# A change to a kernel

A Trainium2 kernel in raw Bass. Each change is traced through the code before it is run; then its result is given, and at the end why.

## The inputs

From the reference program:

~~~python
kernel_name = 'mk_perceiver_d1_seqx_r2_e246e9'
~~~

The reference program's inputs, by name, type and shape:

~~~text
x: float32 [8, 64, 512]
ctx_1024: float32 [8, 1601, 512]
L0_xattn_Wq: float32 [512, 512]
L0_xattn_bq: float32 [512]
L0_xattn_Wk: float32 [512, 512]
L0_xattn_bk: float32 [512]
L0_xattn_Wv: float32 [512, 512]
L0_xattn_bv: float32 [512]
L0_xattn_Wo: float32 [512, 512]
L0_xattn_bo: float32 [512]
L0_attn_Wk: float32 [512, 64]
L0_attn_Wv: float32 [512, 64]
L0_attn_Wq: float32 [8, 512, 64]
L0_attn_Wp: float32 [512, 512]
L0_attn_bp: float32 [512]
L0_ffn_rW: float32 [512, 8]
L0_ffn_rb: float32 [8]
L0_ffn_W1: float32 [8, 512, 2048]
L0_ffn_b1: float32 [8, 2048]
L0_ffn_W2: float32 [8, 2048, 512]
L0_ffn_b2: float32 [8, 512]
L0_ffn_sW1: float32 [2, 512, 2048]
L0_ffn_sb1: float32 [2, 2048]
L0_ffn_sW2: float32 [2, 2048, 512]
L0_ffn_sb2: float32 [2, 512]
~~~

## The kernel

This version passes the check below. Parts that the changes do not touch are left out, as marked.

~~~python
from contextlib import ExitStack
import concourse.bass as bass
from concourse import mybir
F32 = mybir.dt.float32
F32R = mybir.dt.float32r
BF16 = mybir.dt.bfloat16
U32 = mybir.dt.uint32
I32 = mybir.dt.int32
ALU = mybir.AluOpType
ACT = mybir.ActivationFunctionType
AX = mybir.AxisListType
P = 128
D = 512
NB = 8
# ... lines 15 to 23 left out
PER_BATCH = 3
NPART = PER_BATCH * NB
PER = 13
NCH = PER * NB
# ... lines 28 to 32 left out
NSLOT = NCH + 2 * NSH + 1
ROUTE = NCH + 15
PLACE = ROUTE + 2
STEPS = ((0, "w"), (2, "turn"), (3, "q"), (4, "kv"), (5, "sc"), (8, "pt"), (11, "pr"), (13, "t3"), (14, "g"))
# ... lines 37 to 43 stand in the diff
def first(i):
    return PER * (i // 3) + 4 * (i % 3)
def is_tail(n):
    return n % PER == PER - 1
def tokens(n):
    return TAIL if is_tail(n) else P
def place(n):
    b, j = divmod(n, PER)
    return 3 * b + j // 4, j % 4
def part_of(slot):
    b, r = divmod(slot, PER)
    i = PER_BATCH * b + min(r // 4, PER_BATCH - 1)
    return i, slot - first(i)
def products(slot):
    if slot >= NCH:
        return []
    i, d = part_of(slot)
    if i == NPART - 1:
        v, k = ((0, 3), (3, 5), (5, 6), (6, 7), (7, 7))[d], (0, 0)
    elif i % PER_BATCH == PER_BATCH - 1:
        v, k = ((0, 3), (3, 6), (6, 7), (7, 7), (7, 7))[d], ((0, 0), (0, 0), (0, 2), (2, 4), (4, 7))[d]
    else:
        v, k = ((0, 4), (4, 7), (7, 7), (7, 7))[d], ((0, 0), (0, 0), (0, 4), (4, 7))[d]
# ... lines 67 to 72 stand in the diff
def finished(slot):
    den, nrm = [], []
    for b in range(NB):
        lag = slot - PER * b - (PER - 1)
        last = b == NB - 1
        if lag == (2 if last else 3):
            den.append(b)
            if last:
                nrm.append((b, 0, 4))
        if lag == 4 and not last:
# ... lines 83 to 94 left out
def tile(slot, d):
    return next((t for t in range(4) if slot_of(t, d) == slot), None)
def norm(l, t):
    return t if l == 0 else 4 + 2 * t + l - 1
def group(slot):
    if not 0 <= slot < NCH or slot % PER % 2:
        return ()
    return (slot, slot + 1) if slot % PER < PER - 1 else (slot,)
def group_of(n):
    return group(n) or group(n - 1)
def group_before(slot):
    if slot == NCH:
        return group(NCH - 1)
    if not group(slot) or slot == 0:
        return ()
    return group(slot - 2) or group(slot - 1)
# ... lines 111 to 123 left out
def build(nc, x, ctx, tails, wq, bq, wk, bk, wv, bv, wo, bo, ak, av, aq, ap_, abp, rw, rb,
          w1, b1, w2, b2, out):
    st = ExitStack()
    with st:
        def sb(name, shape, dt=F32):
            return st.enter_context(nc.sbuf_tensor(name, shape, dt))
        bank = [st.enter_context(nc.psum_tensor(f"bank{i}", [P, 512], F32)) for i in range(2)]
        sc = st.enter_context(nc.psum_tensor("sc", [P, 4, 512], F32))
        bank += [sc[:, i, :] for i in range(4)]
        bank += [st.enter_context(nc.psum_tensor(f"bank{i}", [P, 512], F32)) for i in range(6, 8)]
# ... lines 134 to 137 left out
        xres = sb("xres", [P, 4, D])
# ... lines 139 to 151 left out
        bkt = sb("bkt", [P, 4])
        bvt = sb("bvt", [P, 4, 64])
        bot = sb("bot", [P, D])
# ... lines 155 to 208 left out
        bkd = sb("bkd", [P, 2])
# ... lines 210 to 212 left out
        def sb1(name, shape, dt=F32):
            return part1.enter_context(nc.sbuf_tensor(name, shape, dt))
        wkh = sb1("wkh", [P, PROD, 2, 256], F32R)
        with ExitStack() as over:
            wks = over.enter_context(nc.sbuf_tensor("wks", [P, PROD, 2, 256], F32))
        wkl = sb1("wkl", [P, PROD, 2, 256], F32R)
        wvh = sb1("wvh", [P, PROD, 2, 256], F32R)
# ... lines 220 to 308 left out
        use = {u: n for n, u in enumerate(uses)}
# ... lines 310 to 313 left out
        def read_of(*what):
            return bank_read[use[what] % 3]
        def reads_up_to(u):
            return sum(uses[m][0] != "up" for m in range(u % 3, u + 1, 3))
        def wait_read(e, *what):
            e.wait_ge(read_of(*what), reads_up_to(use[what]))
# ... lines 320 to 350 left out
        def result(kind, t, f):
            if kind == "k":
                return kk[:, 2 * f:2 * f + 2, 256 * t:256 * t + 256]
            return va[:, 2 * t:2 * t + 2, 256 * f:256 * f + 256]
        def bank_of(kind, i, j):
            return pj_of(kind, i, j)[:].rearrange("p (a n) -> p a n", a=2)
# ... lines 357 to 365 left out
        def sync(e):
# ... lines 367 to 390 left out
            def store_values(j):
                wait_read(e, "vt", j)
                if j == 4:
                    e.dma_start(vtail[:, 64, :], pT[0:8, :]).then_inc(s["vt_out"], 16)
                else:
                    for r in range(2):
                        e.dma_start(vtail[2 * j + r, 0:64, :], va[64 * r:64 * r + 64, j, :]).then_inc(s["vt_out"], 16)
            def load_tail(b):
                if b:
                    e.wait_ge(s["s_pe"], PER * b)
                e.dma_start(ktb[:, :, :].rearrange("p g n -> p (g n)"),
                            ktail[:, 4 * TAIL * b:4 * TAIL * (b + 1)]).then_inc(s["kt_in"], 16)
            def load_tail_values(b):
                if b:
                    e.wait_ge(s["p_pe"], PER * b)
# ... lines 406 to 412 left out
            e.wait_ge(s["cl_pool"], PROD)
            load_ctx(1)
            e.wait_ge(s["kt_out"], 16)
            e.wait_ge(s["vt_out"], 144)
            e.wait_ge(s["q_pe"], 4)
            e.dma_start(wot[:], wo).then_inc(s["wo_in"], 16)
            for n in range(NCH):
# ... lines 420 to 427 left out
                for i in range(2, NPART):
                    if first(i - 2) + 3 == n:
                        e.wait_ge(s["cl_pool"], PROD * i)
# ... lines 431 to 439 left out
                if n == NCH - 6:
                    e.wait_ge(s["cl_pool"], PROD * NPART)
                    load_shared(0)
                    e.wait_ge(s["v_pe"], PROD * (NPART - 1))
                    load_shared(1)
                    e.wait_ge(s["k_pe"], PROD * NPART)
# ... lines 446 to 467 left out
            e.wait_ge(s["s_pe"], NCH - 1)
            load_shared(5)
            e.wait_ge(s["v_pe"], PROD * NPART)
            for n in range(3, 5):
                load_shared(n)
            e.wait_ge(s["p_pe"], NCH)
# ... lines 474 to 510 left out
            for t in range(4):
                e.wait_ge(s["sum_dve"], t + 1)
                e.dma_start(out[t], xres[:, t, :]).then_inc(s["out_in"], 16)
            e.wait_ge(s["out_in"], 64)
        def pool(e):
# ... lines 516 to 544 left out
            def context_lo(i, j):
# ... lines 546 to 550 left out
                e.tensor_tensor(block_lo(i, j), block_raw(i, j), block_hi(i, j).bitcast(F32),
                                ALU.subtract).then_inc(s["cl_pool"], 1)
            def weight_sums(kind, w, n):
# ... lines 554 to 556 left out
                if n == 0:
                    for h in range(2):
                        e.wait_ge((wk_in, wv_in)[kind][h], 16)
                    e.tensor_tensor(out, weight_raw(w, 0, 1), weight_raw(w, 0, 0), ALU.subtract).then_inc(s["wsum_pool"], 1)
                elif n == 1:
                    e.wait_ge(s["wsum_pool"], count)
                    e.tensor_tensor(out, weight_raw(w, 1, 1), sums_[:, 4, :, :], ALU.subtract).then_inc(s["wsum_pool"], 1)
                elif n == 2:
                    e.tensor_tensor(out, weight_raw(w, 1, 1), weight_raw(w, 0, 1), ALU.subtract).then_inc(s["wsum_pool"], 1)
                else:
# ... lines 567 to 571 left out
                    e.tensor_tensor(out, weight_raw(w, 1, 0), sums_[:, 5, :, :], ALU.subtract).then_inc(s["wsum_pool"], 1)
            def weight_lo(kind, hi, lo, n):
                p_ = (6, 4, 5, 1)[n]
                e.wait_ge(s["wsh_act"], 4 * kind + n + 1)
                if n == 2:
                    e.wait_ge(s["wsum_pool"], SUMMED.index((kind, 3)) + 1)
                e.tensor_tensor(lo[:, p_, :, :], (wks, wvs)[kind][:, p_, :, :], hi[:, p_, :, :].bitcast(F32),
                                ALU.subtract).then_inc(s["wsl_pool"], 1)
            def sums(n):
                kn, w, y = tokens(n), n % TR, (n // PER) % 2
                e.wait_ge(s["f_dve"], 2 * n + 2)
                if n:
                    e.wait_ge(s["da_pool"], n)
                if n % PER == 0:
                    if n >= 2 * PER:
                        e.wait_ge(s["d_pe"], n // PER - 1)
                    else:
                        e.wait_ge(s["q_pe"], 4)
                    e.tensor_copy(dacc[0:kn, y, :], tt[0:kn, w, :]).then_inc(s["da_pool"], 1)
                else:
                    e.tensor_tensor(dacc[0:kn, y, :], dacc[0:kn, y, :], tt[0:kn, w, :],
                                    ALU.add).then_inc(s["da_pool"], 1)
            def biased(t):
                wait_rows(e, 1, t)
                e.tensor_tensor(xres[:, t, :], xres[:, t, :], bpt[:], ALU.add).then_inc(s["bp_pool"], 1)
            def rows(l, t):
                e.wait_ge(s["rstd_act"], 2 * norm(l, t) + 2)
                if l == 1 and t:
                    e.wait_ge(s["rows_in"], 16 * t)
                e.tensor_scalar(xa[:], xres[:, t, :], mv[:, t, 0:1], rstd[:, t:t + 1], ALU.subtract,
                                ALU.mult).then_inc(s["xa_pool"], 1)
            def attention_scaled(t):
                e.wait_ge(s["nrm_dve"], t + 1)
                e.tensor_tensor(smv, smv, rs[:].unsqueeze(2).to_broadcast([P, 8, 64]), ALU.mult).then_inc(s["nm_pool"], 1)
            def split_lo(t):
                c = slice(P * (t % 2), P * (t % 2) + P)
                e.wait_ge(s["xh_act"], t + 1)
                e.tensor_tensor(xl[t // 2][:, :, c], xaT[:], xh[t // 2][:, :, c].bitcast(F32),
                                ALU.subtract).then_inc(s["xl_pool"], 1)
            def output_weights_lo(t, what):
                e.wait_ge(s["woh_act"], 2 * t + what + 1)
                e.tensor_tensor(wol[:], wqt[:], woh[:].bitcast(F32), ALU.subtract).then_inc(s["wol_pool"], 1)
            def query_weights_lo(h):
                c = slice(2 * h, 2 * h + 2)
# ... lines 616 to 621 stand in the diff
                weight_sums(1, wvt, n)
# ... lines 623 to 632 stand in the diff
            weight_sums(1, wvt, 3)
            for j in STARTED:
                context_lo(0, j)
# ... lines 636 to 655 stand in the diff
                    if halved(n - 1, what) is not None:
                        output_weights_lo(halved(n - 1, what), what)
            biased(3)
            e.wait_ge(s["wo_pe"], 4)
# ... lines 660 to 696 left out
        def pe(e):
# ... lines 698 to 733 left out
            def tail_values(j):
                dst, kn = take("vt", j), (8 if j == 4 else P)
                col = 260 * (j // 2) + P * (j % 2)
                if j < 3:
                    e.wait_ge(s["kt_dve"], (10, 12, 8)[j])
                if j == 4:
                    e.wait_ge(s["tl_dve"], 3)
                for c in range(4):
                    if j == 0 and c % 2 == 0:
                        e.wait_ge(s["wvl_dve"], c // 2 + 1)
                    for x_, (a, b) in enumerate(three):
                        m = e.matmul(dst[0:kn, :], (ceh, cel)[a][:, c, :] if j == 4 else
                                     (tail_hi, tail_lo)[a][:, c, col:col + P],
                                     (wvh, wvl)[b][:, 2 * (c // 2):2 * (c // 2) + 2, c % 2, :],
                                     start=(c == 0 and x_ == 0), stop=(c == 3 and x_ == 2))
                m.then_inc(s["vt_pe"], 1)
            def product(kind, i, j):
# ... lines 751 to 755 left out
                for a in range(2):
                    r, k_ = slice(P * a, P * a + P), 0
                    for c in range(2):
                        for x_, y in three:
                            w, x = (wkh, wkl, wvh, wvl)[(0 if kind == "k" else 2) + x_], (block_hi, block_lo)[y](i, j)
# ... lines 761 to 765 left out
                                             start=(k_ == 0), stop=(k_ == 5))
                            k_ += 1
                m.then_inc(s["k_pe" if kind == "k" else "v_pe"], 1)
            def scores(n):
# ... lines 770 to 776 stand in the diff
                    e.wait_ge(s["kt_in"], 16 * (b + 1))
                elif k % 2 == 0:
                    wait_read(e, "k", i, (4, 6)[k // 2])
                for g in range(4):
                    for h in range(4):
                        r = slice(32 * h, 32 * h + 32)
                        key = ktb[r, g, :] if is_tail(n) else kk[r, g, k * P:k * P + P]
                        m = e.matmul(sc[0:kn, h, c0 + 64 * g:c0 + 64 * g + 64], key, qc[r, g, 64 * b:64 * b + 64],
                                     start=True, stop=True)
                m.then_inc(s["s_pe"], 1)
            def weighted(n):
                kn, b = tokens(n), n // PER
                head, tail = n % PER == 0, n % PER == PER - 1
                if tail:
                    e.wait_ge(s["vt_in"], 16 * (b + 1))
                else:
                    i, k = place(n)
                    wait_read(e, "v", i, (4, 6)[k // 2])
                e.wait_ge(s["f_dve"], 2 * n + 2)
                if head and b:
                    e.wait_ge(s["un_dve"], b)
                for g in range(4):
                    for h in range(4):
                        value = vat[0:kn, P * g + 32 * h:P * g + 32 * h + 32] if tail else \
                            va[:, place(n)[1], P * g + 32 * h:P * g + 32 * h + 32]
                        m = e.matmul(pob[32 * h:32 * h + 32, 64 * g:64 * g + 64], value,
                                     tt[0:kn, n % TR, 256 * h + 64 * g:256 * h + 64 * g + 64],
                                     start=(head and g == 0), stop=(tail and g == 3), skip_group_check=True)
                m.then_inc(s["p_pe"], 1)
            def denominators(b):
                dst = take("d", b)
                e.wait_ge(s["da_pool"], PER * b + PER)
# ... lines 809 to 864 left out
            def self_keys(t):
                dst = take("kv", t)
                if t == 0:
                    e.wait_ge(s["small_in"], 224)
# ... lines 869 to 917 left out
            def queries(g):
# ... lines 919 to 926 left out
                m.then_inc(s["q_pe"], 1)
# ... lines 928 to 941 left out
            def shared_up(s_):
# ... lines 943 to 948 left out
                elif s_ < 4:
                    e.wait_ge(s["f_dve"], 2 * NCH)
# ... lines 951 to 965 left out
            def shared_down(s_):
# ... lines 967 to 971 left out
                if s_ == 0:
                    e.wait_ge(s["f_dve"], 2 * NCH)
# ... lines 974 to 1006 left out
            def turn_fetched(k):
# ... lines 1008 to 1014 left out
                for c in range(4):
                    m = e.transpose(bank[3 if k else 1][:, P * c:P * c + P], xr[:, k % 2, P * c:P * c + P], ident[:])
                m.then_inc(s["tg_pe"], 1)
            for n in range(NSLOT):
                if tile(n, 0) is not None:
                    output(tile(n, 0))
                if tile(n, 3) is not None:
                    self_queries(tile(n, 3))
                if tile(n, 4) is not None:
                    self_keys(tile(n, 4))
                if tile(n, 5) is not None:
                    self_scores(tile(n, 5))
                if tile(n, 8) is not None:
                    turn_attention(tile(n, 8))
                if tile(n, 11) is not None:
# ... lines 1030 to 1043 stand in the diff
                if tile(n, 2) is not None:
                    turn_rows(tile(n, 2))
                if tile(n, 13) is not None:
                    turn_third(tile(n, 13))
                for b in finished(n)[0]:
                    denominators(b)
                for made_ in products(n):
# ... lines 1051 to 1119 left out
        def act(e):
            def context_hi(i, j):
                if j in (0, 1, 6):
                    e.wait_ge(s["ctx_in"], 16 * (i + 1))
                else:
                    e.wait_ge(s["cs_dve"], 4 * i + {5: 1, 2: 2, 3: 3, 4: 4}[j])
                if i == 0 and j == 0:
                    e.wait_ge(s["tl_dve"], 3)
                elif i == 0 and j == 6:
                    e.wait_ge(s["kt_out"], 16)
# ... lines 1130 to 1154 stand in the diff
                e.copy(hi[:, p_, :, :], (wks, wvs)[kind][:, p_, :, :]).then_inc(s["wsh_act"], 1)
            def root(l, t):
                e.wait_ge(s["bn_dve"], 2 * norm(l, t) + 2)
                e.activation(sd[:, t:t + 1], mv[:, t, 1:2], ACT.Ln, bias=epsb[:, 0:1]).then_inc(s["rstd_act"], 1)
                e.wait_ge(s["rstd_act"], 2 * norm(l, t) + 1)
                e.activation(rstd[:, t:t + 1], sd[:, t:t + 1], ACT.Exp, scale=-0.5).then_inc(s["rstd_act"], 1)
            def turned_hi(t, src):
                e.wait_ge(s["xt_pe"], t + 1)
                e.copy(xTh[:, :, t * P:(t + 1) * P],
                       src[:].rearrange("p (c k) -> p c k", c=4)).then_inc(s["xth_act"], 1)
            def exponentials(t, half):
                e.wait_ge(s["sm_dve"], 2 * t + 2)
                for a in range(4 * half, 4 * half + 4):
                    m = e.activation(smv[:, a, :], smv[:, a, :], ACT.Exp, bias=mx[:, a:a + 1],
                                     accum_out=rs[:, a:a + 1])
                m.then_inc(s["exp_act"], 1)
            def split_hi(t):
                wait_read(e, "t3", t)
                if t == 2:
                    e.wait_ge(s["v_pe"], PROD * NPART)
                e.copy(xh[t // 2][:, :, P * (t % 2):P * (t % 2) + P], xaT[:]).then_inc(s["xh_act"], 1)
            def output_weights_hi(t, what):
# ... lines 1177 to 1181 left out
                e.copy(woh[:], wqt[:]).then_inc(s["woh_act"], 1)
            def weights_hi(m):
                un = unit_split(m)
                e.wait_ge(ring_in[slot(un)], ring_value(un))
                if m == 0:
                    e.wait_ge(s["k_pe"], PROD * NPART)
                elif m == 1:
                    e.wait_ge(s["v_pe"], PROD * NPART)
                wait_weights(e, m)
                e.copy(wsh[m % 3][:], ring[slot(un)][:]).then_inc(s["wh_act"], 1)
# ... lines 1192 to 1200 left out
            for h in range(2):
                c = slice(2 * h, 2 * h + 2)
                e.wait_ge(wk_in[h], 16)
                e.copy(wkh[:, c, :, :], halves_of(wkt, h)).then_inc(s["wkh_act"], 1)
                e.wait_ge(tails_in[h], 16)
                e.copy(tail_hi[:, c, :], tail_raw[:, c, :]).then_inc(s["th_act"], 1)
            for h in range(2):
                m = e.copy(ceh[:, :, 4 * h:4 * h + 4], tail_raw[:, :, 260 * h + 256:260 * h + 260])
            m.then_inc(s["th_act"], 1)
            for h in range(2):
                c = slice(2 * h, 2 * h + 2)
# ... lines 1212 to 1241 stand in the diff
                if d == 2 and not last:
                    context_hi(i + 1, 6)
                for m in group(n):
                    kn = tokens(m)
# ... lines 1246 to 1252 stand in the diff
                if d == 2 and last and i + 1 < NPART:
                    context_hi(i + 1, 6)
                for m in group(n):
                    w, kn = m % TR, tokens(m)
                    for hb in range(2):
# ... lines 1258 to 1276 stand in the diff
                for half in range(2):
                    if tile(n, 5 + half) is not None and tile(n, 5 + half) < 3:
                        exponentials(tile(n, 5 + half), half)
                if tile(n, 11) is not None:
                    root(2, tile(n, 11))
                if tile(n, 14) is not None:
                    split_hi(tile(n, 14))
                for what in range(2):
                    if halved(n, what) is not None:
# ... lines 1286 to 1302 left out
                if n == PLACE + 2:
                    e.wait_ge(s["wt_pe"], 1)
                    e.copy(wT, bank[1][:, 0:P]).then_inc(s["wT_act"], 1)
            e.wait_ge(s["rt_dve"], RT_INT)
            blocks = e.value_load(kint[0:1, 15:16], min_val=0, max_val=NBLK)
            def routed(k):
                y = k % 2
                for q in range(4):
# ... lines 1311 to 1318 left out
                    for jj in range(4):
                        j = 4 * q + jj
                        m = e.activation(hg[:, q % 2, P * jj:P * jj + P], bank[q % 2][:, P * jj:P * jj + P], ACT.Gelu,
                                         bias=b1r[:, k, j:j + 1])
# ... lines 1323 to 1331 left out
                e.activation(yr[:, y, :] if k < NDIR else yh, bank[2][:], ACT.Identity, scale=tab[:, k, 1:2]).then_inc(s["yh_act"], 1)
# ... lines 1333 to 1348 left out
        def vector(e):
            def tail_keys(h, g):
                src = bank[g if h else 4 + g]
                e.wait_ge(s["kt_pe"], 4 * h + g + 1)
                b = slice(4 * h, 4 * h + 4)
                e.tensor_scalar(kts[:, b, g, 0:64], src[:, 0:256].rearrange("p (b n) -> p b n", b=4), bkt[:, g:g + 1],
                                None, ALU.add).then_inc(s["kt_dve"], 1)
                e.tensor_scalar(kts[:, b, g, 64], src[:, 256:260], bkt[:, g:g + 1], None, ALU.add).then_inc(s["kt_dve"], 1)
            def tail_values(j):
                src = pj_of("vt", j)
                e.wait_ge(s["vt_pe"], j + 1)
                e.tensor_copy(*((pT[0:8, :], src[0:8, :]) if j == 4 else (va[:, j, :], src[:]))).then_inc(read_of("vt", j), 1)
            def context_sum(i, n):
                if n == 0:
                    e.wait_ge(s["ctx_in"], 16 * (i + 1))
                    if i == 0:
                        e.wait_ge(s["vt_pe"], 5)
                        e.wait_ge(s["kt_out"], 16)
                    elif i >= 2:
                        e.wait_ge(s["v_pe"], PROD * (i - 1))
                elif n != 2:
                    e.wait_ge(s["cs_dve"], 4 * i + (n, 2)[n // 3])
                if n == 3 and i:
                    e.wait_ge(s["v_pe"], PROD * (i - 1) + 5)
                j, a, b, op = ((5, stg[:, 0, :, :], stg[:, 2, :, :], ALU.subtract),
                               (2, stg[:, 3, :, :], block_sum(i, 5), ALU.subtract),
                               (3, stg[:, 2, :, :], stg[:, 3, :, :], ALU.add),
                               (4, stg[:, 1, :, :], block_sum(i, 2), ALU.subtract))[n]
                e.tensor_tensor(block_sum(i, j), a, b, op).then_inc(s["cs_dve"], 1)
            def joined(kind, i, j):
# ... lines 1379 to 1386 stand in the diff
                elif j == 3 and kind == "k":
                    for g in range(2):
                        m = e.scalar_tensor_tensor(c22[:, g, :], src[:, g, :], bkd[:, g:g + 1], c21[:, g, :], ALU.add, ALU.add)
                    m.then_inc(read, 1)
                elif j == 3:
                    e.tensor_tensor(c22, src, c21, ALU.add).then_inc(read, 1)
                elif j == 4:
                    e.tensor_tensor(c12, src, c22, ALU.add).then_inc(read, 1)
                elif j == 5:
                    e.tensor_tensor(c22, src, c22, ALU.add)
                    e.tensor_tensor(c21, src, c21, ALU.add).then_inc(read, 1)
                else:
                    e.tensor_tensor(c21, src, c21, ALU.add).then_inc(read, 1)
            def batch_sums(b):
                e.wait_ge(s["p_pe"], PER * b + PER)
# ... lines 1402 to 1404 left out
            def weights(n, hb):
                kn, t_ = tokens(n), weights_view(n, tokens(n), hb)
                e.wait_ge(s["ex_act"], 2 * n + hb + 1)
                e.scalar_tensor_tensor(t_, score_read(n, kn, hb), 0.0, t_, ALU.max, ALU.add).then_inc(s["f_dve"], 1)
            def stats_of(l, t):
                e.bn_stats(stats[:, t, :], xres[:, t, :]).then_inc(s["bn_dve"], 1)
                e.wait_ge(s["bn_dve"], 2 * norm(l, t) + 1)
                e.bn_aggr(mv[:, t, :], stats[:, t, :]).then_inc(s["bn_dve"], 1)
            def rows(l, t):
                e.wait_ge(s["rstd_act"], 2 * norm(l, t) + 2)
                if l == 1:
                    e.wait_ge(s["rows_in"], 16 * t)
                e.tensor_scalar(xa[:] if l else xn[:, t, :], xres[:, t, :], mv[:, t, 0:1], rstd[:, t:t + 1],
                                ALU.subtract, ALU.mult).then_inc(s["xa_dve" if l else "xn_dve"], 1)
            def turned_lo(t, src):
                e.wait_ge(s["xth_act"], t + 1)
                e.tensor_tensor(xTl[:, :, t * P:(t + 1) * P], src[:].rearrange("p (c k) -> p c k", c=4),
                                xTh[:, :, t * P:(t + 1) * P].bitcast(F32), ALU.subtract).then_inc(s["xt_dve"], 1)
            def rows_turned(t):
                e.wait_ge(s["xa_pe"], t + 1)
                e.wait_ge(s["xl_pool"], t)
                e.tensor_copy(pT, pj_of("turn", t)[:]).then_inc(read_of("turn", t), 1)
            def self_queries(t):
                e.wait_ge(s["q2_pe"], t + 1)
                e.tensor_copy(Q2[:].rearrange("p (b h t) -> p b h t", b=2, h=4),
                              pj_of("q", t)[:].rearrange("p (h b t) -> p b h t", b=2, h=4)).then_inc(read_of("q", t), 1)
            def self_keys(t):
                src = pj_of("kv", t)
# ... lines 1433 to 1438 left out
                e.tensor_copy(V2[:], src[:, P:2 * P]).then_inc(read_of("kv", t), 1)
            def masked(t):
# ... lines 1441 to 1443 left out
                e.scalar_tensor_tensor(smv, pj_of("sc", t)[:].rearrange("p (a s) -> p a s", s=64), ASCALE,
                                       mask[:].unsqueeze(1).to_broadcast([P, 8, 64]), ALU.mult,
                                       ALU.add).then_inc(read_of("sc", t), 1)
# ... lines 1447 to 1457 left out
            def attention_turned(t):
                e.wait_ge(s["pt_pe"], t + 1)
                e.tensor_copy(pT, pj_of("pt", t)[:]).then_inc(read_of("pt", t), 1)
            def attended(t, b):
                ov = oT[:].rearrange("p (h b t) -> p h b t", h=4, b=2)
                e.wait_ge(s["o_pe"], 2 * t + b + 1)
                src = pj_of("o", t, b)[:, 0:256].rearrange("p (h t) -> p h t", h=4)
                if t == 3:
                    e.tensor_copy(ov[:, :, b, :], src).then_inc(read_of("o", t, b), 1)
                else:
                    hv = oTh[:].rearrange("p (h b t) -> p h b t", h=4, b=2)[:, :, b, :]
                    lv = oTl[:].rearrange("p (h b t) -> p h b t", h=4, b=2)[:, :, b, :]
                    e.tensor_copy(hv, src).then_inc(s["oh_dve"], 1)
                    e.wait_ge(s["oh_dve"], 2 * t + b + 1)
                    e.tensor_tensor(lv, src, hv.bitcast(F32), ALU.subtract).then_inc(read_of("o", t, b), 1)
            def self_output(t):
                e.wait_ge(s["pr_pe"], t + 1)
                e.wait_ge(s["bp_pool"], t + 1)
                e.tensor_tensor(xres[:, t, :], pj_of("pr", t)[:], xres[:, t, :],
                                ALU.add).then_inc(read_of("pr", t), 1)
            def third_turned(t):
                e.wait_ge(s["t3_pe"], t + 1)
                e.tensor_copy(pT, pj_of("t3", t)[:]).then_inc(read_of("t3", t), 1)
            def split_lo(t):
                c = slice(P * (t % 2), P * (t % 2) + P)
                e.wait_ge(s["xh_act"], t + 1)
                e.tensor_tensor(xl[t // 2][:, :, c], xaT[:], xh[t // 2][:, :, c].bitcast(F32),
                                ALU.subtract).then_inc(s["xl_dve"], 1)
            def gated(t):
                e.wait_ge(s["gate_pe"], t + 1)
                e.tensor_tensor(gates[:, t, :], pj_of("g", t)[:, 0:8], rbt[:], ALU.add).then_inc(read_of("g", t), 1)
            def weights_split(m):
                e.wait_ge(s["wh_act"], m + 1)
                e.tensor_tensor(wsl[m % 3][:], ring[slot(unit_split(m))][:], wsh[m % 3][:].bitcast(F32),
                                ALU.subtract).then_inc(s["wl_dve"], 1)
            def hidden(s_):
# ... lines 1494 to 1496 left out
                elif s_ == 0:
                    e.wait_ge(s["p_pe"], NCH)
                e.tensor_scalar(hh[:, s_ % 4, :], hr[:, s_ % 2, :], 0.5, None, ALU.mult).then_inc(s["hd_dve"], 1)
                e.wait_ge(s["hd_dve"], 2 * s_ + 1)
                e.scalar_tensor_tensor(hl[:, s_ % 4, :], hr[:, s_ % 2, :], 0.5, hh[:, s_ % 4, :].bitcast(F32), ALU.mult,
                                       ALU.subtract).then_inc(s["hd_dve"], 1)
            def denominators(b):
# ... lines 1504 to 1506 left out
                e.tensor_copy(rden, pj_of("d", b)[:, 0:256]).then_inc(read_of("d", b), 1)
            def normalised(b, g, n):
# ... lines 1509 to 1520 left out
                if b >= NB - 2:
                    e.tensor_tensor(cT[:, gs, qs], cU[:, y, gs, :], bvt[:, gs, :], ALU.add).then_inc(s["cr_dve"], 1)
                    return
                e.tensor_tensor(cU[:, y, gs, :], cU[:, y, gs, :], bvt[:, gs, :], ALU.add).then_inc(s["cr_dve"], 1)
# ... lines 1525 to 1527 left out
                e.tensor_tensor(cTl[:, gs, qs], cU[:, y, gs, :], cTh[:, gs, qs].bitcast(F32),
                                ALU.subtract).then_inc(s["cr_dve"], 1)
            def output(t):
# ... lines 1531 to 1536 stand in the diff
                c = slice(2 * h, 2 * h + 2)
                e.wait_ge(s["wkh_act"], h + 1)
                e.tensor_tensor(wkl[:, c, :, :], halves_of(wkt, h), wkh[:, c, :, :].bitcast(F32),
                                ALU.subtract).then_inc(s["wkl_dve"], 1)
                e.wait_ge(s["th_act"], h + 1)
                e.tensor_tensor(tail_lo[:, c, :], tail_raw[:, c, :], tail_hi[:, c, :].bitcast(F32),
                                ALU.subtract).then_inc(s["tl_dve"], 1)
            e.wait_ge(s["th_act"], 3)
            for h in range(2):
                m = e.tensor_tensor(cel[:, :, 4 * h:4 * h + 4], tail_raw[:, :, 260 * h + 256:260 * h + 260],
                                    ceh[:, :, 4 * h:4 * h + 4].bitcast(F32), ALU.subtract)
            m.then_inc(s["tl_dve"], 1)
            for h in range(2):
                c = slice(2 * h, 2 * h + 2)
                e.wait_ge(s["wvh_act"], h + 1)
                e.tensor_tensor(wvl[:, c, :, :], halves_of(wvt, h), wvh[:, c, :, :].bitcast(F32),
# ... lines 1553 to 1561 stand in the diff
                    stats_of(0, t)
                for t in range(2 * h, 2 * h + 2):
# ... lines 1564 to 1584 stand in the diff
            e.wait_ge(s["zero_dve"], 1)
# ... lines 1586 to 1592 stand in the diff
                instruction.then_inc(s["rt_dve"], 1)
                count[0] += 1
                e.wait_ge(s["rt_dve"], count[0])
            def experts_chosen():
# ... lines 1597 to 1601 left out
                step(e.tensor_tensor(pr[:, :, 0], top[:, :, 1], top[:, :, 0], ALU.subtract))
# ... lines 1603 to 1617 left out
            def block_starts():
# ... lines 1619 to 1624 left out
                src = nbk[:, 1, :]
                for n_, d in enumerate((1, 2, 4)):
                    step(e.tensor_copy(ends[:, n_, 0:d], src[:, 0:d]))
                    step(e.tensor_tensor(ends[:, n_, d:8], src[:, d:8], src[:, 0:8 - d], ALU.add))
                    src = ends[:, n_, :]
# ... lines 1630 to 1654 left out
            def added(t, src):
                e.tensor_tensor(xres[:, t, :], xres[:, t, :], src, ALU.add).then_inc(s["add_dve"], 1)
# ... lines 1657 to 1660 left out
            def fetched(k):
                y = k % 2
                e.wait_ge(s["tg_pe"], k + 1)
                if k >= 2:
                    e.wait_ge(s["ru_pe"], 4 * (k - 2) + 4)
                e.tensor_copy(xg[:, y, :, :],
# ... lines 1667 to 1673 stand in the diff
                    weights_split(0)
                if n == NCH - 1:
                    weights_split(1)
                if d == 0 and i + 1 < NPART:
                    for m in range(3):
                        context_sum(i + 1, m)
                t = tile(n, 0)
                if t is not None:
                    if t == 0:
                        e.wait_ge(s["xr_dve"], 4)
# ... lines 1684 to 1705 left out
                if tile(n, 12) == 3:
                    rows(2, 3)
                if tile(n, 13) is not None:
                    third_turned(tile(n, 13))
                t = tile(n, 14)
                if t is not None:
                    gated(t)
                    if t == 3:
                        split_lo(t)
                if tile(n, 9) is not None:
                    for b in range(2):
# ... lines 1717 to 1732 stand in the diff
                    weights_split(2)
                if NCH <= n < NCH + 2 * NSH:
                    hidden(n - NCH)
                    if n > NCH and n - NCH + 2 < 32:
# ... lines 1737 to 1752 left out
            def routed(k):
                for q in range(4):
# ... lines 1755 to 1763 left out
                    e.tensor_tensor(hTl[:, 4 * q:4 * q + 4, :], hv, hTh[:, 4 * q:4 * q + 4, :].bitcast(F32),
                                    ALU.subtract).then_inc(s["rh_dve"], 1)
# ... lines 1766 to 1777 left out
                if k >= NDIR:
                    e.wait_ge(s["yh_act"], k + 1)
                    e.scalar_tensor_tensor(yl, bank[2][:], tab[:, k, 1:2], yh.bitcast(F32), ALU.mult,
                                           ALU.subtract).then_inc(s["yl_dve"], 1)
# ... lines 1782 to 1791 left out
            for t in range(4):
                e.wait_ge(s["end_pe"], t + 1)
                e.tensor_tensor(xres[:, t, :], bank[4 + t][:], xres[:, t, :], ALU.add).then_inc(s["sum_dve"], 1)
# ... lines 1795 to 1800 left out
def kernel(**inputs):
# ... lines 1802 to 1806 left out
    def rows(w):
        return c(w.reshape(4, P, -1).transpose(1, 0, 2))
# ... lines 1809 to 1845 left out
~~~

## The check

Each version is built for the chip and then run in the instruction-level simulator with its race detector on. The run must end, and the outputs must be finite and agree with the reference within bounds. A version can fail by a data race, a semaphore race, a deadlock, NaN or inf, wrong values, a read of memory that it has not written, or a refusal by the build. The simulator fills memory that was never written with NaN and refuses most reads of bytes that still belong to an earlier tile.

## Change 1, to the kernel above

~~~diff
--- before.py
+++ after.py
@@ -37,7 +37,7 @@
 PROD = 7
 PAD = 1
 WPOS = (0, 2, 5, 4, 3, 6, 1)
-ORDER = (3, 5, 0, 1, 2, 4, 6)
+ORDER = (0, 1, 3, 2, 5, 4, 6)
 STARTED = (0, 1, 3, 5, 2, 4, 6)
 SUMMED = ((0, 0), (0, 1), (0, 2), (1, 0), (1, 1), (1, 2), (0, 3), (1, 3))
 LAST_TILE = (0, 1, 2, 3, 4, 5, 5, 6, 7, 8, 8, 9, 10, 11, 12)
@@ -67,6 +67,10 @@
     return [("v", i, j) for j in range(*v)] + [("k", i + 1, j) for j in range(*k)]
 def made(i, j):
     return (STARTED if i == 0 else ORDER).index(j) + 1 + PROD * i
+def held(n):
+    if n == group_of(n)[0]:
+        return group(n - 2)[0] if group(n - 2) else group(n - 1)[0]
+    return n - 2 if n % PER >= 2 else n - 3
 def ending(slot, lag):
     b, r = divmod(slot - (PER - 1) - lag, PER)
     return b if r == 0 and 0 <= b < NB else None
@@ -616,6 +620,7 @@
                 e.wait_ge(s["wqh_act"], h + 1)
                 e.tensor_tensor(wol[:, c, :], wqt[:, c, :], woh[:, c, :].bitcast(F32),
                                 ALU.subtract).then_inc(s["wql_pool"], 1)
+            e.wait_ge(s["wvl_dve"], 2)
             for n in range(3):
                 weight_sums(0, wkt, n)
             for n in range(3):
@@ -623,10 +628,10 @@
             for n in range(2):
                 weight_lo(0, wkh, wkl, n)
             weight_sums(0, wkt, 3)
+            for n in range(2, 4):
+                weight_lo(0, wkh, wkl, n)
             for h in range(2):
                 query_weights_lo(h)
-            for n in range(2, 4):
-                weight_lo(0, wkh, wkl, n)
             for n in range(2):
                 weight_lo(1, wvh, wvl, n)
             e.memset(K2[:], 0.0).then_inc(s["k2_pool"], 1)
@@ -636,20 +641,20 @@
             for n in range(2, 4):
                 weight_lo(1, wvh, wvl, n)
             for n in range(NCH + 3):
+                if tile(n, 7) is not None and tile(n, 7) < 3:
+                    attention_scaled(tile(n, 7))
                 if 1 <= n < NCH + 1:
                     sums(n - 1)
+                if tile(n, 12) is not None and tile(n, 12) < 3:
+                    rows(2, tile(n, 12))
                 i, d = part_of(n) if n < NCH else (NPART, 0)
                 if i + 1 < NPART:
-                    for j in ((3, 5), (0, 1, 2, 4), (6,), (), ())[d]:
+                    for j in ((), ORDER[:6], (6,), (), ())[d]:
                         context_lo(i + 1, j)
                 if tile(n, 1) is not None and tile(n, 1) < 3:
                     rows(1, tile(n, 1))
                 if tile(n, 3) is not None and tile(n, 3) < 3:
                     biased(tile(n, 3))
-                if tile(n, 7) is not None and tile(n, 7) < 3:
-                    attention_scaled(tile(n, 7))
-                if tile(n, 12) is not None and tile(n, 12) < 3:
-                    rows(2, tile(n, 12))
                 if tile(n, 14) is not None and tile(n, 14) < 3:
                     split_lo(tile(n, 14))
                 for what in range(2):
@@ -770,7 +775,7 @@
                 i, k = place(n)
                 b, c0, kn = n // PER, 256 * (n - group_of(n)[0]), tokens(n)
                 if n >= 2:
-                    e.wait_ge(s["f_dve"], 2 * group_of(n)[0])
+                    e.wait_ge(s["f_dve"], 2 * held(n) + 2)
                 else:
                     e.wait_ge(s["q_act"], 4)
                 if is_tail(n):
@@ -1030,14 +1035,18 @@
                     self_output(tile(n, 11))
                 if tile(n, 14) is not None:
                     gate(tile(n, 14))
-                for m in group(n):
+                for m in group(n)[:1]:
                     scores(m)
                 if tile(n, 9) is not None:
                     for b in range(2):
                         attended(tile(n, 9), b)
                 if n == NCH - 1:
                     shared_up(1)
-                for m in group_before(n):
+                for m in group_before(n)[:1]:
+                    weighted(m)
+                for m in group(n)[1:]:
+                    scores(m)
+                for m in group_before(n)[1:]:
                     weighted(m)
                 if NCH + 1 < n < NCH + 2 * NSH:
                     shared_up(n - NCH)
@@ -1130,25 +1139,6 @@
                 elif i and j in (0, 1, 6):
                     e.wait_ge(s["v_pe"], PROD * (i - 1) + j + 1)
                 e.copy(block_hi(i, j), block_raw(i, j)).then_inc(s["ch_act"], 1)
-            def first_product(kind, i):
-                out, src = result(kind, 1, 0), bank_of(kind, i, 0)
-                if kind == "k":
-                    e.wait_ge(s["k_pe"], PROD * i + 1)
-                    if i == 0:
-                        e.wait_ge(s["bk_in"], 16)
-                        e.wait_ge(s["q_pe"], 4)
-                    else:
-                        e.wait_ge(s["s_pe"], first(i - 1) + 4)
-                    for g in range(2):
-                        m = e.activation(out[:, g, :], src[:, g, :], ACT.Identity, bias=bkt[:, g:g + 1])
-                else:
-                    e.wait_ge(s["v_pe"], PROD * i + 1)
-                    if i == 0:
-                        e.wait_ge(s["vt_out"], 144)
-                    else:
-                        e.wait_ge(s["p_pe"], first(i - 1) + 4)
-                    m = e.copy(out, src)
-                m.then_inc(read_of(kind, i, 0), 1)
             def weight_hi(kind, hi, n):
                 p_ = (6, 4, 5, 1)[n]
                 e.wait_ge(s["wsum_pool"], SUMMED.index((kind, (2, 0, 1, 3)[n])) + 1)
@@ -1212,30 +1202,31 @@
                 e.wait_ge(wv_in[h], 16)
                 e.copy(wvh[:, c, :, :], halves_of(wvt, h)).then_inc(s["wvh_act"], 1)
             e.wait_ge(s["eps_dve"], 1)
-            for t in range(4):
+            for t in range(2):
+                root(0, t)
+            for n in range(3):
+                weight_hi(0, wkh, n)
+            for t in range(2, 4):
                 root(0, t)
             for h in range(2):
                 c = slice(2 * h, 2 * h + 2)
                 e.wait_ge(wq_in[h], 16)
                 e.copy(woh[:, c, :], wqt[:, c, :]).then_inc(s["wqh_act"], 1)
-            for n in range(2):
-                weight_hi(0, wkh, n)
-            for t in range(4):
-                turned_hi(t, bank[2 + t % 2])
-            for n in range(2, 4):
-                weight_hi(0, wkh, n)
-            for n in range(2):
+            weight_hi(0, wkh, 3)
+            for t in range(2):
+                turned_hi(t, bank[2 + t])
+            for n in range(3):
                 weight_hi(1, wvh, n)
+            for t in range(2, 4):
+                turned_hi(t, bank[t])
             for j in STARTED:
                 context_hi(0, j)
-            for n in range(2, 4):
-                weight_hi(1, wvh, n)
+            weight_hi(1, wvh, 3)
             e.wait_ge(s["bias_dve"], 2)
             for g in range(4):
                 e.wait_ge(s["q_pe"], g + 1)
                 e.activation(qc[:, g, :], bank[QUERY[g]][:], ACT.Identity, bias=bqs[:, g:g + 1],
                              scale=XSCALE).then_inc(s["q_act"], 1)
-            first_product("k", 0)
             for n in range(NSLOT):
                 i, d = part_of(n) if n < NCH else (NPART, 0)
                 last = i % PER_BATCH == PER_BATCH - 1
@@ -1246,7 +1237,7 @@
                     if m >= TR:
                         e.wait_ge(s["da_pool"], m - TR + 1)
                         e.wait_ge(s["p_pe"], m - TR + 1)
-                    e.wait_ge(s["s_pe"], group(n)[-1] + 1)
+                    e.wait_ge(s["s_pe"], m + 1)
                     for hb in range(2):
                         e.activation(weights_view(m, kn, hb), score_read(m, kn, hb), ACT.Relu,
                                      scale=-1.0).then_inc(s["t_act"], 1)
@@ -1258,19 +1249,12 @@
                         r = slice(512 * hb, 512 * hb + 512)
                         e.wait_ge(s["t_act"], 2 * m + hb + 1)
                         e.activation(tt[0:kn, w, r], tt[0:kn, w, r], ACT.Ln, bias=1.0).then_inc(s["ln_act"], 1)
-                    if m == n and d == 0 and n < NCH:
-                        first_product("v", i)
-                        if i + 1 < NPART:
-                            context_hi(i + 1, 3)
-                            context_hi(i + 1, 5)
-                    elif m == n and d == 2 and i + 1 < NPART:
-                        first_product("k", i + 1)
                     for hb in range(2):
                         r = slice(512 * hb, 512 * hb + 512)
                         e.wait_ge(s["ln_act"], 2 * m + hb + 1)
                         e.activation(tt[0:kn, w, r], tt[0:kn, w, r], ACT.Exp, scale=-1.0).then_inc(s["ex_act"], 1)
                 if d == 1 and i + 1 < NPART:
-                    for j in (0, 1, 2, 4):
+                    for j in ORDER[:6]:
                         context_hi(i + 1, j)
                 if tile(n, 0) is not None:
                     root(1, tile(n, 0))
@@ -1379,8 +1363,23 @@
                 src, read = bank_of(kind, i, j), read_of(kind, i, j)
                 c11, c12, c21, c22 = (result(kind, t, f) for t in range(2) for f in range(2))
                 e.wait_ge(s["k_pe" if kind == "k" else "v_pe"], PROD * i + j + 1)
-                wait_read(e, kind, i, j - 1)
-                if j == 1:
+                if j:
+                    wait_read(e, kind, i, j - 1)
+                elif kind == "k" and i == 0:
+                    e.wait_ge(s["q_pe"], 4)
+                elif kind == "k":
+                    e.wait_ge(s["s_pe"], first(i - 1) + 4)
+                elif i == 0:
+                    e.wait_ge(s["vt_out"], 144)
+                else:
+                    e.wait_ge(s["p_pe"], first(i - 1) + 4)
+                if j == 0 and kind == "k":
+                    for g in range(2):
+                        m = e.tensor_scalar(c21[:, g, :], src[:, g, :], bkt[:, g:g + 1], None, ALU.add)
+                    m.then_inc(read, 1)
+                elif j == 0:
+                    e.tensor_copy(c21, src).then_inc(read, 1)
+                elif j == 1:
                     e.tensor_tensor(c11, src, c21, ALU.add).then_inc(read, 1)
                 elif j == 2:
                     e.tensor_tensor(c21, src, c21, ALU.add).then_inc(read, 1)
@@ -1531,6 +1530,8 @@
                 e.wait_ge(s["wo_pe"], t + 1)
                 e.tensor_tensor(xres[:, t, :], pj_of("w", t)[:], xres[:, t, :],
                                 ALU.add).then_inc(read_of("w", t), 1)
+            def residual(t):
+                e.tensor_tensor(xres[:, t, :], xres[:, t, :], bot[:], ALU.add).then_inc(s["xr_dve"], 1)
             e.memset(ones[:], 1.0).then_inc(s["ones_dve"], 1)
             e.memset(epsb[:], EPS).then_inc(s["eps_dve"], 1)
             for h in range(2):
@@ -1553,9 +1554,9 @@
                                 ALU.subtract).then_inc(s["wvl_dve"], 1)
             e.wait_ge(s["bk_in"], 16)
             e.wait_ge(s["tl_dve"], 3)
-            e.tensor_tensor(bkd[:], bkt[:, 2:4], bkt[:, 0:2], ALU.subtract).then_inc(s["bias_dve"], 1)
             for g in range(4):
                 tail_keys(0, g)
+            e.tensor_tensor(bkd[:], bkt[:, 2:4], bkt[:, 0:2], ALU.subtract).then_inc(s["bias_dve"], 1)
             for h in range(2):
                 e.wait_ge(x_in[h], 16)
                 for t in range(2 * h, 2 * h + 2):
@@ -1564,21 +1565,23 @@
                     rows(0, t)
                 for g in range(2 * h, 2 * h + 2):
                     tail_keys(1, g)
-            for j in range(2):
-                tail_values(j)
+            e.wait_ge(s["small_in"], 224)
+            tail_values(0)
+            residual(0)
+            tail_values(1)
             for t in range(2):
                 turned_lo(t, bank[2 + t])
             tail_values(2)
+            residual(1)
             for t in range(2, 4):
                 turned_lo(t, bank[t])
-            for j in range(3, 5):
-                tail_values(j)
+            tail_values(3)
+            for t in range(2, 4):
+                residual(t)
+            tail_values(4)
             for n in range(4):
                 context_sum(0, n)
-            e.wait_ge(s["small_in"], 224)
             e.tensor_scalar(bqs[:], bqt[:], XSCALE, None, ALU.mult).then_inc(s["bias_dve"], 1)
-            for t in range(4):
-                e.tensor_tensor(xres[:, t, :], xres[:, t, :], bot[:], ALU.add).then_inc(s["xr_dve"], 1)
             e.wait_ge(s["iota_pool"], 6)
             e.tensor_copy(iota8[:], iotai[:, 0:8]).then_inc(s["iota_dve"], 1)
             e.memset(blank[:], 0.0).then_inc(s["zero_dve"], 1)
@@ -1586,7 +1589,7 @@
             e.tensor_copy(blank[:, :, 2], iotai[:, 248:248 + NBLK]).then_inc(s["zero_dve"], 1)
             e.tensor_copy(kio[:], iotai[:, P:P + 120].rearrange("p (k e) -> p k e", e=8)).then_inc(s["iota_dve"], 1)
             e.wait_ge(s["bias_dve"], 1)
-            for j in range(1, PROD):
+            for j in range(PROD):
                 joined("k", 0, j)
             count = [0]
             def step(instruction):
@@ -1667,7 +1670,7 @@
                               bank[3 if k else 1][:].rearrange("p (c k) -> p c k", c=4)).then_inc(s["xg_dve"], 1)
             for n in range(NSLOT):
                 i, d = part_of(n) if n < NCH else (NPART, 0)
-                todo = [p_ for p_ in products(n) if p_[2]]
+                last = i % PER_BATCH == PER_BATCH - 1
                 if n % PER == 0 and 0 < n <= NCH:
                     batch_sums(n // PER - 1)
                 if n == NCH - 4:
@@ -1717,16 +1720,16 @@
                         attended(tile(n, 9), b)
                 for b in finished(n)[0]:
                     denominators(b)
-                before = 2 if group(n) and not is_tail(n) or d == 1 and i % PER_BATCH == PER_BATCH - 1 else 1
-                for p_ in todo[:before]:
+                before = ((2, 1, 2, 1, 1) if last else (2, 0, 2, 0))[d]
+                for p_ in products(n)[:before]:
                     joined(*p_)
-                if d == 1 and i + 1 < NPART:
-                    context_sum(i + 1, 3)
                 for m in group(n - 1)[1:] + group(n)[:1]:
                     weights(m, 0)
                     weights(m, 1)
-                for p_ in todo[before:]:
+                for p_ in products(n)[before:]:
                     joined(*p_)
+                    if p_ == ("v", i, 4) and i + 1 < NPART:
+                        context_sum(i + 1, 3)
                 for b, g, m in finished(n)[1]:
                     normalised(b, g, m)
                 if n == NCH + 1:
~~~

### Trace

1. Hunks in order.
 - `ORDER` becomes (0,1,3,2,5,4,6), which feeds `made`.
 - New `held(n)`.
 - Pool prologue: a `wvl_dve` wait is added and `weight_lo(0, 2..3)` moves ahead of `query_weights_lo`.
 - Pool loop: `attention_scaled` and `rows(2)` move, and `context_lo` is gathered at d=1.
 - `scores` waits on `held`, and the PE interleaves `scores` with `weighted`.
 - ACT loses `first_product`. Its prologue is reordered, the Relu waits `s_pe >= m + 1`, and `context_hi` is gathered at d=1.
 - Vector: `joined` takes j=0, `residual` is spread through the prologue, `bkd` moves, `before` is a table, and `context_sum(i+1, 3)` follows `joined("v", i, 4)`.

2. `ORDER` and its producers. ACT for i>0 issues `ORDER[:6]` at d=1 and 6 at d=2. Pool issues `ORDER[:6]` at d=1 and 6 at d=2. Both streams are 0,1,3,2,5,4,6, so `made(i,j)` counts them correctly. Part 0 keeps `STARTED` on both engines. `context_hi` waits `{5: 1, 2: 2, 3: 3, 4: 4}` on `cs_dve`, which matches the context_sum order 5,2,3,4. Blocks 3 and 5 are now split later than before, after the `v_pe` waits of 0 and 1, so reuse of their buffers only becomes safer.

3. Can `context_sum(i+1, 3)` at its new place starve ACT? Products at d=1 hold ("v",i,4) both in a normal part (range 4..7) and in a batch-last part (3..6). The sum therefore runs once per part, in slot d=1. DVE reaches it after `weights` of the slot, which need `ex_act`. ACT issues the Exps of group(n) before its d=1 `context_hi`. There is no cycle, and the inner wait `PROD * (i - 1) + 5` is for product v4, which the join has already awaited.

4. `joined` with j=0. The tuple gives c21 = result(1,0), the same destination as the removed `out`. The bias is `bkt[:, g:g + 1]`, also as before, and the PSUM input is single, so the operands are legal for VectorE. The removed waits go with it: `q_pe` 4, `s_pe first(i-1)+4`, `vt_out` 144 and `p_pe first(i-1)+4` all reappear. `bk_in` is waited earlier by DVE. The range is `range(PROD)` for part 0, and `products(n)` is no longer filtered by `p_[2]`, so every `k` and `v` product still gets one read increment.

5. Does j=0 on DVE deadlock against `weights`? Slot 4, part 1, d=0, before=2: joined("v",1,0) needs `p_pe >= 4`, hence weighted(3), which needs `f_dve >= 8`. weights(3) run at slot 3 through `group(n - 1)[1:]`. That is earlier on DVE, so it is met. Slot 2, d=2: joined("k",1,0) needs `s_pe >= 4`. scores(3) waits held(3)=1, `f_dve >= 4`, and weights(1) run at slot 1. It is met. A batch-last part at slot 10 is alike: `s_pe >= 12` needs scores(11), whose held is 9.

6. `held` values: n=4 gives 2 (f>=6), n=5 gives 3 (f>=8), n=12 gives 10 (f>=22), n=13 gives group(12)[0]=12 (f>=26), n=14 gives 11 (f>=24). Each waits for the last reader of the same column half. As to bytes, no score is overwritten before DVE has read it.

7. Banks are a separate question. `sc` is `[P, 4, 512]` F32: each h is one 2 KiB bank. scores writes `sc[0:kn, h, c0 + 64 * g:...]`, with `c0 = 256 * (n - group_of(n)[0])`. So both members of a group lie in the same four banks and the same partitions, at columns 0..255 and 256..511. Nothing in the changed code moves them to different banks.

8. Slot 0 by hand. PE runs `scores(0)`, 16 matmuls, with `s_pe` = 1 at the end. `attended`, if present, and `weighted` (group_before(0) = ()) add nothing here. Next is `scores(1)`: n<2, so it waits only for `q_act` 4, already met. It writes columns 256..511 of banks h=0..3. ACT meanwhile waits `s_pe >= m + 1` = 1 and runs the Relu on `score_read(0, ...)`. The body of score_read is left out, but it must read chunk 0's scores, which scores(0) put in those four banks. ACT's read and PE's write touch one bank and one quadrant, and no wait lies between them. The old wait `group(n)[-1] + 1` = 2 ordered exactly this pair.

9. A middle trip. At slot 4, scores(4) starts at `f_dve >= 6`, that is after weights(2). DVE's weights(3), counts 7 and 8, reads columns 256..511 of the banks while PE writes columns 0..255. The old wait was `2 * group_of(n)[0]` = 8 and covered it. Then scores(5) waits f>=8 but not ACT's Relu of chunk 4, which is released by `s_pe >= 5`. So ACT read against PE write recurs in every two-member group. The Trainium skill's page on PSUM states that two engines on one bank and quadrant at once collide even at disjoint columns, that hardware does not arbitrate, and that guarding must be by bank rather than by address.

10. Could `start=True` also spoil values? It clears the bank's written bits, not the data, and every score matmul is its own group with `start=True, stop=True`. Values survive apart from the collision.

11. Prologue counts. weight_hi(0, 0..2) needs `wsum_pool` 3, 1, 2, and weight_hi(0,3) needs 7. Pool reaches 7 after weight_lo(0,0..1), which needs wsh 1 and 2. The wsh order on ACT stays kind 0 n=0..3, then kind 1 n=0..3, matching `4 * kind + n + 1`. `wvl_dve` 2 depends on early ACT copies only, so it cannot cycle back to Pool. Waits in lines 567-571 are not printed.

12. `residual(t)` reads `bot` after `small_in` 224. That wait now precedes tail_values(0). The issue of the small loads is left out; if it sat behind `vt_out` this would hang, but no printed line puts it there. xres is read earlier by stats and rows on DVE. `bias_dve` still reaches 2, with bkd first.

13. Pool moves: `sums` keeps its waits. `attention_scaled` waits `nrm_dve`, and `rows(2)` waits `rstd_act`. The slots of tiles are left out, so overlap of xa users is not settled; both rows calls remain on one queue.

14. Weighing. The count logic, the moved joins and the orders hold on the printed lines. The outstanding fault is the loss of bank-level ordering on `sc`: first met at slot 0, ACT's Relu(0) against PE's scores(1), then DVE's weights(3) against PE's scores(4). It is unordered on every schedule, and the check counts a bank conflict among data races. The remaining chance is that the detector judges only by bytes, where the columns are disjoint. The forecast is a PSUM bank conflict.

Verdict before the run: it fails with a data race (chance of passing: 33 in 100).

### Result

The version failed with a data race.

~~~text
PsumBankConflict: PSUM bank conflict (core 0): Activation READ(sc) and the earlier PE WRITE(sc) both use PSUM bank 2, partitions 0-31, and nothing orders them: the earlier instruction is PE instruction #401 and engine Activation is only synchronized with PE instructions through #392.
Prior Instruction I-502 :  PE Matmult out=[dt.float32@sc_set+384:[[2048, 128], [1, 64]]] in=[dt.float32@qc_set+1024:[[2048, 32], [1, 64]], dt.float32@kk_set+1152:[[2048, 32], [1, 128]]] start_tensor_calc=True stop_tensor_calc=True tile_size=(32, 128) tile_position=(0, 0) 
Current Instruction I-15656 : ACT Activation wait:S[s_pe]>=1 out=[dt.float32@tt_set:[[4096, 128], [1, 512]]] in=[dt.float32@sc_set:[[2048, 128], [512, 2], [1, 256]], 0, -1, 0] func=ActivationFunctionType.Relu  update:S[t_act]++1
~~~

## Trying a fix

Step 8 found it: PE #401 writes `sc` at 384 (256 + 64*2) from key 1152, so `scores(1)`, g=2, h=0; Activation, synced through #392, waits only `s_pe` 1. Step 9's weights(3) has the same slip. Both waits must cover whole groups again; the interleaving stays.

~~~diff
--- before.py
+++ after.py
@@ -69,7 +69,5 @@
     return (STARTED if i == 0 else ORDER).index(j) + 1 + PROD * i
 def held(n):
-    if n == group_of(n)[0]:
-        return group(n - 2)[0] if group(n - 2) else group(n - 1)[0]
-    return n - 2 if n % PER >= 2 else n - 3
+    return group_of(n)[0] - 1
 def ending(slot, lag):
     b, r = divmod(slot - (PER - 1) - lag, PER)
@@ -1238,5 +1236,5 @@
                         e.wait_ge(s["da_pool"], m - TR + 1)
                         e.wait_ge(s["p_pe"], m - TR + 1)
-                    e.wait_ge(s["s_pe"], m + 1)
+                    e.wait_ge(s["s_pe"], group(n)[-1] + 1)
                     for hb in range(2):
                         e.activation(weights_view(m, kn, hb), score_read(m, kn, hb), ACT.Relu,
~~~

Scores now start after every DVE read of the preceding group, and Relu after the last score of its own. The Exps follow both Relus on ACT, so the DVE reads stay ordered. New risk: `weighted` of the older chunk now stands before the score that Relu awaits. Its `f_dve` and value-join waits are met in earlier slots, so no cycle shows. A fault in left-out prologue or tile lines could still be hidden. Chance of passing: 77 in 100.

The patched version passed the check.

The run confirms that the patched version passes; no chip run was made. The patch cures the conflict by ordering whole groups, keeping the PE order of `scores` and `weighted`; it gives up the per-chunk releases of `held` and Relu. "Step 9's weights(3) has the same slip" is false: scores(4) waits for the join of ("k", 1, 4), issued after weights(3). By the printed waits, weights(1) and scores(2) lacked order.

## Why change 1 failed

The Trainium skill's page on PSUM decides it: the accesses of two engines must be kept apart by bank and quadrant, and disjoint columns give no safety. Before the change, `group(n)[-1] + 1` on ACT and `2 * group_of(n)[0]` on PE kept each group's writes and reads apart. On a chip, by that page, overlapping accesses would raise `PSUM_COLLISION` and return wrong data.

The trace in hindsight. Steps 7 and 8 decided it, and the message names the pair of step 8; its input pattern bears out what step 8 assumed of the unseen `score_read`.

Step 9's DVE pair, weights(3) against scores(4), which step 14 repeats, is false. Besides `f_dve >= 6`, scores(4) has k = 0 and runs `wait_read(e, "k", i, (4, 6)[k // 2])` for ("k", 1, 4). DVE issues that join in slot 3 after weights(3), because `before` is 0 there, so the wait orders the pair. The gap that step 9 looked for shows at scores(2): `held(2)` is 0, so it waits for `f_dve >= 2`, while weights(1) brings counts 3 and 4, and its key wait, for ("k", 0, 6), is met by a join before the slots. No run reported that pair.

Step 14's "unordered on every schedule" is right for ACT in slot 0. Its doubt whether the detector judges by bytes is settled: the message names a bank and its partitions, although the columns are disjoint.

Steps 11 to 13 left prologue, `small_in` and Pool doubts open on left-out lines. The patched version keeps those hunks and passes, so they did no harm in the simulator.

To carry over. When a wait on a group of PSUM writes is loosened to one member, check whether the members share a bank and quadrant; disjoint columns do not make the other engine's access safe.
